# A change to a kernel

A Trainium2 kernel in raw Bass. Each change is traced through the code before it is run; then its result is given, and at the end why.

## The inputs

From the reference program:

~~~python
kernel_name = 'mk_conv_seq_d2_conv_nchw256_r2_6fe9de'
~~~

The reference program's inputs, by name, type and shape:

~~~text
x: float32 [8, 128, 32, 32]
L0_conv_norm_w: float32 [128]
L0_conv_norm_b: float32 [128]
L0_conv_wq: float32 [128, 128]
L0_conv_bq: float32 [128]
L0_conv_wk: float32 [128, 128]
L0_conv_bk: float32 [128]
L0_conv_wv: float32 [128, 128]
L0_conv_bv: float32 [128]
L0_conv_wp: float32 [128, 128]
L0_conv_bp: float32 [128]
L1_conv_w1: float32 [49, 32]
L1_conv_b1: float32 [32]
L1_conv_w2: float32 [32, 3]
L1_conv_b2: float32 [3]
L1_conv_wr: float32 [128, 128]
~~~

## The kernel

This version passes the check below. Parts that the changes do not touch are left out, as marked.

~~~python
from contextlib import ExitStack
import numpy as np
import concourse.bass as bass
from concourse import mybir
F32 = mybir.dt.float32
F32R = mybir.dt.float32r
ALU = mybir.AluOpType
ACT = mybir.ActivationFunctionType
AX = mybir.AxisListType
B, C, SIDE = 8, 128, 32
N = SIDE * SIDE
P = 128
HALF = 512
TILES = N // P
GROUPS = 16
GN_EPS = 1e-6
SCALE = float(C) ** -0.5
TAPS = 7
NK = TAPS * TAPS
KEPS = 1e-8
NZ = 7
CH = 16 * NZ
NF = (NK + 1) // 2
UA = 2 * CH + 2 * NF
UB = 4 * NZ
UR = UA + TILES * UB
UW = TILES * UA + UB
HID = 32
T_U1, T_U2, T_PR, T_EX, T_COS = 0, HALF, 2 * HALF, 2 * HALF + 2 * P, 2 * HALF + 2 * P + 2 * CH
T_END = T_COS + N
# ... lines 31 to 102 left out
M_EYE, M_AVG, M_MASK, M_SEL = 0, P, 2 * P, 2 * P + 16
M_XY = M_SEL + NF
M_ONES = M_XY + 2
M_MEAN = M_ONES + NK
M_TR = M_MEAN + 1
M_END = M_TR + NK
ML_P2, ML_P, ML_ABS, ML_BIG, ML_TINY, ML_RB = 0, 1, 3, 5, 6, 7
ML_S, ML_A, ML_SQ, ML_N2, ML_NR = 8, 10, 12, 14, 15
ML_M, ML_D, ML_GE, ML_SC, ML_SGN, ML_NN, ML_RN = 16, 17, 18, 20, 22, 23, 24
ML_UV, ML_LAM, ML_L2, ML_E, ML_K, ML_RS = 25, 27, 28, 29, 30, 31
GAM = 2 * NZ * CH
def attention_filter_kernel(nc, x, norm_w, norm_b, wq, bq, wk, bk, wv, bv, wp, bp, w1, b1, w2, b2,
# ... lines 115 to 117 left out
    with ExitStack() as ctx:
        def sb(name, shape, dt=F32):
            return ctx.enter_context(nc.sbuf_tensor(name, shape, dt))
        def sem(name):
            return ctx.enter_context(nc.semaphore(name))
        X = sb("X", [P, B * N])
        T = sb("T", [P, N])
        HNH, HNL = sb("HNH", [P, N], F32R), sb("HNL", [P, N], F32R)
        QH, QL = sb("QH", [P, N], F32R), sb("QL", [P, N], F32R)
        KH, KL = sb("KH", [P, N], F32R), sb("KL", [P, N], F32R)
        VH, VL = sb("VH", [P, TILES, P], F32R), sb("VL", [P, TILES, P], F32R)
        E = sb("E", [P, 4 * N])
        ETH = sb("ETH", [P, 2 * TILES * HALF], F32R)
        ETL = sb("ETL", [P, 2 * TILES * HALF], F32R)
        XTH, XTL = sb("XTH", [P, TILES, P], F32R), sb("XTL", [P, TILES, P], F32R)
        R = sb("R", [P, B * UR])
        ANH, ANL = sb("ANH", [P, UW], F32R), sb("ANL", [P, UW], F32R)
        SYN = sb("SYN", [P, T_END])
        MISC = sb("MISC", [P, M_END])
        WRAW = E[:, 0:5 * P].rearrange("p (i c) -> p i c", i=5)
        WT = E[:, 5 * P:9 * P].rearrange("p (i c) -> p i c", i=4)
        WPT = E[:, 9 * P:10 * P]
        WH, WL = sb("WH", [P, 4, P], F32R), sb("WL", [P, 4, P], F32R)
        VEC = sb("VEC", [P, 6])
        BQS, BVP = sb("BQS", [P, 1]), sb("BVP", [P, 1])
        STAT = sb("STAT", [P, B, 12])
        MV = sb("MV", [P, B, 2])
        GM, GD, GS = sb("GM", [P, B]), sb("GD", [P, B]), sb("GS", [P, B])
        GA, GB, GP = sb("GA", [P, B]), sb("GB", [P, B]), sb("GP", [P, 1])
        GP2, NR0 = sb("GP2", [P, 1]), sb("NR0", [P, 1])
        NMX, RS, RI = sb("NMX", [P, 2]), sb("RS", [P, 4]), sb("RI", [P, 4])
        W1, B1, W2 = sb("W1", [NK, HID]), sb("B1", [HID, 1]), sb("W2", [HID, 3])
        W2R, B2 = sb("W2R", [HID, 3, NK]), sb("B2", [NK, 3])
        C25, W1S, HIDV = sb("C25", [NF, B]), sb("W1S", [NF, HID]), sb("HIDV", [HID, B])
        ML = sb("ML", [NK, 33, B])
        MSQ, MS2 = T[:, 0:2 * B * NF], T[:, 2 * B * NF:3 * B * NF]
        MAB = T[:, 5 * P:5 * P + B * NF]
        K = sb("K", [NK, 2 * B])
        G3S = sb("G3S", [NK, P])
        PS = ctx.enter_context(nc.psum_tensor("PS", [P, 8 * HALF], F32))
        eye = MISC[:, M_EYE:M_EYE + P]
        avg = MISC[:, M_AVG:M_AVG + P]
        QI, KI, VI, RI_ = 0, 1, 2, 3
        def s_bank(t):
            return PS[:, (t % 2) * N:(t % 2 + 1) * N]
        def bank(i, n=HALF, parts=P):
            return PS[0:parts, i * HALF:i * HALF + n]
        ET_BANK, PV_BANK, MISC_BANK = 4, 6, 7
        at = [0]
        def carve(n):
            a = at[0]
            at[0] += n
            return ETH[:, a:a + n], ETL[:, a:a + n]
        SYH, SYL = carve(T_END)
        RTH, RTL = carve(4 * P)
        V3H, V3L = carve(P)
        VTH, VTL = carve(4 * P)
        GH, GL = carve(4 * CH)
        ZH, ZL = carve(N)
        KBH, KBL = carve(P)
        GAMS, GAM3S = E[0:NK, 0:GAM], E[0:NK, GAM:GAM + NK * NK]
        KHAT, KX, ZF, GF = E[:, 0:N], E[:, N:2 * N], E[:, 2 * N:3 * N], E[:, 3 * N:3 * N + 4 * CH]
        RST = T[:, 0:4 * P]
        R3S = T[0:NK, 4 * P:5 * P]
        GC = T[0:CH, 5 * P:5 * P + B * 4 * NZ]
        G3C = E[0:NK, 3 * N + 4 * CH:3 * N + 4 * CH + B * NK]
        names = """d_x0 d_xs d_w d_vec d_misc d_ana d_syn d_mlp d_gam d_out
            p_wt p_bvp p_w1s v_w1s a_root p_gn1 p_gn2 v_wt v_wpt v_wpv v_bvp v_bqs v_wl a_wh v_st v_gn g_gn a_ah g_al v_w2r
            v_t a_hh g_hl p_q a_qh v_ql p_k a_kh v_kl p_s v_mx a_exp v_ri g_scl p_tr a_hi v_lo
            p_pv v_x1 g_x1 p_xt a_xh v_xl p_v a_vh v_vl p_u a_ur
            v_m2 a_mag p_c25 v_c25 p_hid v_hid p_par v_ml v_n2 a_nr a_lam v_ex a_ex p_sum v_k p_kt p_g g_one v_g g_sl a_sh
            g_rst p_rt a_rth v_rtl p_r3 a_r3 v_g3s p_v3 a_v3h v_v3l v_gf a_gh v_gl p_vt a_vth v_vtl
            a_kbh v_kbl p_kh a_kh2 g_kx p_z v_z a_zh g_zl p_o v_o""".split()
        s = {n: sem(n) for n in names}
        block = ctx.enter_context(nc.Block())
        def passes(hi1, lo1, hi2, lo2):
            return ((hi1, hi2), (hi1, lo2), (lo1, hi2))
        def attention(run, eng):
            run(0, True, False, True)
            with eng.Fori(1, B - 1) as b:
                run(b, True, True, True)
            run(B - 1, True, True, False)
            run(B, False, True, False)
        def synthesis(first, step, eng):
            first()
            step(0, 3)
            with eng.Fori(1, B - 3) as i:
                step(i, 3)
            for i in range(B - 3, B):
                step(i, B - 1 - i)
        def is_later(n):
            return not isinstance(n, int) or n > 0
        @block.sync
        def _(sp):
            sp.dma_start(X[:, 0:N], x_v[0]).then_inc(s["d_x0"], 16)
            sp.dma_start(MISC[:], misc).then_inc(s["d_misc"], 16)
            for i, w in enumerate((wq, wk, wv, wp, wr)):
                sp.dma_start(WRAW[:, i, :], w).then_inc(s["d_w"], 16)
            for b in range(1, B):
                sp.dma_start(X[:, b * N:(b + 1) * N], x_v[b]).then_inc(s["d_xs"], 16)
            sp.dma_start(SYN[:], syn).then_inc(s["d_syn"], 16)
            sp.wait_ge(s["p_tr"], 2 * TILES * B)
            sp.dma_start(GAMS, gam).then_inc(s["d_gam"], 16)
            sp.dma_start(GAM3S, gam3).then_inc(s["d_gam"], 16)
            with sp.Fori(0, B) as b:
                sp.wait_ge(s["v_o"], 2 * b + 2)
                sp.dma_start(out_v[:, bass.ds(b, 1), :], X[:, bass.ds(b * N, N)])\
                    .then_inc(s["d_out"], 16)
            sp.wait_ge(s["d_out"], 16 * B)
        @block.tensor
        def _(pe):
            def mm(o, a, b_, start, stop):
                return pe.matmul(o, a, b_, start=start, stop=stop)
            pe.wait_ge(s["d_misc"], 16)
# ... lines 232 to 237 left out
            mm(bank(PV_BANK)[:, 0:P], WRAW[:, 2, :], WPT, True, True)
            mm(bank(PV_BANK)[:, P:P + 1], WPT, VEC[:, 4:5], True, True).then_inc(s["p_bvp"], 1)
            def group_norm(cols, n):
                lo, hi = cols
                pe.wait_ge(s["v_gn"], 6 * n + 1)
                mm(bank(PV_BANK)[:, 256:256 + hi - lo], avg, MV[:, lo:hi, 0], True, True)\
                    .then_inc(s["p_gn1"], 1)
                pe.wait_ge(s["v_gn"], 6 * n + 3)
                mm(bank(PV_BANK)[:, 288:288 + hi - lo], avg, GD[:, lo:hi], True, True)\
                    .then_inc(s["p_gn2"], 1)
            pe.wait_ge(s["v_bvp"], 1)
            group_norm((0, 1), 0)
            def project(w, bias_sem, base):
                for h in range(2):
                    o = PS[:, base + h * HALF:base + (h + 1) * HALF]
                    for n, (a, r) in enumerate(passes(WH[:, w, :], WL[:, w, :],
                                                      HNH[:, h * HALF:(h + 1) * HALF],
                                                      HNL[:, h * HALF:(h + 1) * HALF])):
                        ins = mm(o, a, r, n == 0, n == 2)
                    ins.then_inc(s[bias_sem], 1)
            def scores(b, t):
                q0 = slice(t * P, (t + 1) * P)
                for n, (a, r) in enumerate(passes(QH[:, q0], QL[:, q0], KH, KL)):
                    for h in range(2):
                        ins = mm(s_bank(t)[:, h * HALF:(h + 1) * HALF], a,
                                 r[:, h * HALF:(h + 1) * HALF], n == 0, n == 2)
                ins.then_inc(s["p_s"], 1)
            def transposes(b, t, after_first=True):
                pe.wait_ge(s["g_scl"], TILES * b + t + 1)
                for k in range(2):
                    if after_first:
                        pe.wait_ge(s["v_lo"], 2 * (TILES * b + t) + k - 1)
                    for j in range(4):
                        c0 = (t % 4) * N + (4 * k + j) * P
                        ins = pe.transpose(bank(ET_BANK + k)[:, j * P:(j + 1) * P],
                                           E[:, c0:c0 + P], eye)
                    ins.then_inc(s["p_tr"], 1)
            def values(b, h, c, first=False):
                if c == 0:
                    pe.wait_ge(s["v_lo"], 16 * b + 8 * h + 8)
                    if not first:
                        pe.wait_ge(s["v_x1"], 2 * b + h)
                if h == 0 and c == 0:
                    pe.wait_ge(s["v_vl"], 2 * b + 1)
                if h == 0 and c == 2:
                    pe.wait_ge(s["v_vl"], 2 * b + 2)
                for j in (2 * c, 2 * c + 1):
                    e0 = (h * TILES + j) * HALF
                    for n, (a, r) in enumerate(passes(VH[:, j, :], VL[:, j, :],
                                                      ETH[:, e0:e0 + HALF], ETL[:, e0:e0 + HALF])):
                        ins = mm(bank(PV_BANK), a, r, j == 0 and n == 0, j == TILES - 1 and n == 2)
                if c == 3:
                    ins.then_inc(s["p_pv"], 1)
            def x1_transposes(p, h):
                pe.wait_ge(s["v_x1"], 2 * p + h + 1)
                for j in range(4):
                    c0 = h * HALF + j * P
                    ins = pe.transpose(bank(MISC_BANK)[:, j * P:(j + 1) * P], T[:, c0:c0 + P], eye)
                ins.then_inc(s["p_xt"], 1)
            def project_v(b, h):
                for j in range(4):
                    t0 = (4 * h + j) * P
                    for n, (a, r) in enumerate(passes(HNH[:, t0:t0 + P], HNL[:, t0:t0 + P],
                                                      WH[:, VI, :], WL[:, VI, :])):
                        ins = mm(bank(MISC_BANK)[:, j * P:(j + 1) * P], a, r, n == 0, n == 2)
                ins.then_inc(s["p_v"], 1)
# ... lines 304 to 319 left out
            def image(b, cur, prev, nxt):
# ... lines 321 to 331 left out
                for t in range(TILES):
                    if cur:
# ... lines 334 to 341 left out
                        if t >= 2:
                            transposes(b, t - 2, after_first=prev or t > 2)
                    if prev:
                        if t == 0 and not cur:
                            transposes(p, 6)
                            values(p, 0, 2)
# ... lines 348 to 350 left out
                        if t == 2:
                            values(p, 1, 0)
                            if cur:
                                pe.wait_ge(s["a_ur"], b)
                            else:
# ... lines 356 to 358 left out
                            values(p, 1, 1)
                        if t == 4:
                            values(p, 1, 2)
                        if t == 5:
                            values(p, 1, 3)
                    if cur:
                        if t == 4:
                            if prev:
                                pe.wait_ge(s["v_xl"], 2 * p + 1)
                            project_v(b, 0)
                        if t == 5:
                            pe.wait_ge(s["v_vl"], 2 * b + 1)
                            project_v(b, 1)
                            if not prev:
                                group_norm((1, B), 1)
                    if t == 6:
                        if prev:
                            if cur:
                                pe.wait_ge(s["v_vl"], 2 * b + 2)
                            else:
                                pe.wait_ge(s["v_xl"], 2 * p + 1)
                            x1_transposes(p, 1)
                        if cur:
                            if not prev:
                                pe.wait_ge(s["v_gn"], 12)
                            values(b, 0, 0, first=not prev)
                    if t == 7:
                        if prev:
                            analysis(p)
                        if cur:
                            values(b, 0, 1)
            attention(image, pe)
            A, D = bank(6), bank(7)
            pe.wait_ge(s["v_x1"], 2 * B)
            pe.wait_ge(s["d_mlp"], 16 * 4)
            mm(A[0:NF, 128:128 + HID], MISC[0:NK, M_SEL:M_SEL + NF], W1[:], True, True)\
                .then_inc(s["p_w1s"], 1)
            pe.wait_ge(s["a_mag"], 1)
            for b in range(B):
                ins = mm(A[0:NF, b:b + 1], MAB[:, b * NF:(b + 1) * NF],
                         MISC[:, M_MEAN:M_MEAN + 1], True, True)
            ins.then_inc(s["p_c25"], 1)
            pe.wait_ge(s["v_c25"], 1)
            mm(D[0:HID, 0:B], W1S[:], C25[:], True, True).then_inc(s["p_hid"], 1)
            pe.wait_ge(s["v_hid"], 1)
            for j in range(3):
                ins = mm(A[0:NK, 32 + j * B:32 + (j + 1) * B], W2R[:, j, :], HIDV[:], True, True)
            ins.then_inc(s["p_par"], 1)
            def rt(n, again):
                pe.wait_ge(s["g_rst"], 2 * n + 2)
                if again:
                    pe.wait_ge(s["v_rtl"], n)
                for i in range(4):
                    ins = pe.transpose(bank(4)[0:CH, i * P:(i + 1) * P],
                                       RST[:, i * CH:(i + 1) * CH], eye)
                ins.then_inc(s["p_rt"], 1)
            def r3(n):
                pe.wait_ge(s["v_rtl"], n + 1)
                m = 0
                for c in range(2):
                    w = slice(T_PR + c * P, T_PR + (c + 1) * P)
                    d_ = slice((2 + c) * P, (3 + c) * P)
                    for a, r in passes(SYH[0:CH, w], SYL[0:CH, w], RTH[0:CH, d_], RTL[0:CH, d_]):
                        ins = mm(bank(5)[:, 0:P], a, r, m == 0, m == 5)
                        m += 1
                ins.then_inc(s["p_r3"], 1)
            def v3(n):
                pe.wait_ge(s["a_r3"], n + 1)
                pe.wait_ge(s["v_g3s"], n + 1)
                mm(bank(5)[:, P:2 * P], G3S[:], R3S, True, True).then_inc(s["p_v3"], 1)
            def vt(n):
                pe.wait_ge(s["v_v3l"], n + 1)
                pe.wait_ge(s["v_gl"], n + 1)
                for i in range(4):
# ... lines 433 to 435 left out
                    if i >= 2:
                        w = slice(T_EX + (i - 2) * CH, T_EX + (i - 1) * CH)
                        jobs += passes(SYH[0:NK, w], SYL[0:NK, w], V3H[0:NK, :], V3L[0:NK, :])
                    for m, (a, r) in enumerate(jobs):
                        ins = mm(bank(6)[0:CH, d_], a, r, m == 0, m == len(jobs) - 1)
                ins.then_inc(s["p_vt"], 1)
            def khat(n, h, again):
                if h == 0:
                    pe.wait_ge(s["v_kbl"], n + 1)
                if again:
                    pe.wait_ge(s["a_kh2"], 2 * n + h - 1)
                w = slice(T_COS + h * HALF, T_COS + (h + 1) * HALF)
                for m, (a, r) in enumerate(passes(KBH[0:NK, :], KBL[0:NK, :],
                                                  SYH[0:NK, w], SYL[0:NK, w])):
                    ins = mm(bank(2 + h), a, r, m == 0, m == 2)
                ins.then_inc(s["p_kh"], 1)
            def z(b, h):
                pe.wait_ge(s["v_vtl"], b + 1)
                jobs = []
                d_ = slice((2 + h) * P, (3 + h) * P)
                for a, r in passes(VTH[0:CH, d_], VTL[0:CH, d_], SYH[0:CH, T_U2:T_U2 + HALF],
                                   SYL[0:CH, T_U2:T_U2 + HALF]):
                    jobs.append((bank(h), a, r))
                w = slice(T_U1 + h * 256, T_U1 + (h + 1) * 256)
                grid = bank(h).rearrange("c (h w) -> c h w", w=SIDE)
                for i in range(2):
                    d_ = slice(i * P, (i + 1) * P)
                    for a, r in passes(VTH[0:CH, d_], VTL[0:CH, d_], SYH[0:CH, w], SYL[0:CH, w]):
                        jobs.append((grid[:, :, 16 * i:16 * (i + 1)], a,
                                     r.rearrange("c (h w) -> c h w", w=16)))
                for m, (o, a, r) in enumerate(jobs):
                    ins = mm(o, a, r, m == 0, m == len(jobs) - 1)
                ins.then_inc(s["p_z"], 1)
            def mix(b, h):
                pe.wait_ge(s["g_zl"], 2 * b + h + 1)
                if h == 1 or is_later(b):
                    pe.wait_ge(s["v_o"], 2 * b + h)
                d_ = slice(h * HALF, (h + 1) * HALF)
                for m, (a, r) in enumerate(passes(WH[:, RI_, :], WL[:, RI_, :], ZH[:, d_], ZL[:, d_])):
                    ins = mm(bank(7), a, r, m == 0, m == 2)
                ins.then_inc(s["p_o"], 1)
            def kernel_and_borders():
                pe.wait_ge(s["a_ex"], 1)
                mm(A[0:NK, 64:64 + B], MISC[0:NK, M_ONES:M_ONES + NK], ML[:, ML_K, :], True, True)\
                    .then_inc(s["p_sum"], 1)
                pe.wait_ge(s["v_k"], 1)
                pe.wait_ge(s["d_gam"], 32)
                mm(D[0:NK, 128:128 + B], MISC[0:NK, M_TR:M_TR + NK], K[:, 0:B], True, True)\
                    .then_inc(s["p_kt"], 1)
                for i in range(NK):
                    mm(bank(4)[0:NK, i * B:(i + 1) * B], GAM3S[:, i * NK:(i + 1) * NK],
                       K[:, 0:B], True, True)
                pe.wait_ge(s["v_k"], 2)
                pe.wait_ge(s["a_r3"], 1)
                for i in range(2 * NZ):
                    ins = mm(bank(5)[0:CH, i * 2 * B:(i + 1) * 2 * B],
                             GAMS[:, i * CH:(i + 1) * CH], K[:], True, True)
                ins.then_inc(s["p_g"], 1)
            def first():
                rt(0, False)
                r3(0)
                kernel_and_borders()
                khat(0, 0, False)
                pe.wait_ge(s["v_g"], 3)
                v3(0)
                khat(0, 1, False)
                vt(0)
                rt(1, True)
            def step(i, more):
                z(i, 0)
                z(i, 1)
                if more:
                    r3(i + 1)
                    khat(i + 1, 0, True)
                    v3(i + 1)
                    khat(i + 1, 1, True)
                mix(i, 0)
                if more:
                    vt(i + 1)
                mix(i, 1)
                if more > 1:
                    rt(i + 2, True)
            synthesis(first, step, pe)
        @block.scalar
        def _(act):
            for i, v in enumerate((norm_w, norm_b, bq, bk, bv, bp)):
                act.dma_start(VEC[:, i:i + 1], v.rearrange("(c a) -> c a", a=1))\
                    .then_inc(s["d_vec"], 16)
            act.dma_start(R[:, 0:UW], ana).then_inc(s["d_ana"], 16)
            act.dma_start(W1[:], w1).then_inc(s["d_mlp"], 16)
            act.dma_start(B1[:], b1.rearrange("(c a) -> c a", a=1)).then_inc(s["d_mlp"], 16)
            act.dma_start(W2[:], w2).then_inc(s["d_mlp"], 16)
            act.dma_start(B2[:], b2.rearrange("(a c) -> a c", a=1).broadcast_to([NK, 3]))\
                .then_inc(s["d_mlp"], 16)
            act.wait_ge(s["v_wpv"], 1)
            act.activation(WH[:], WT, ACT.Copy).then_inc(s["a_wh"], 1)
            def hn_hi(b):
                act.wait_ge(s["v_t"], b + 1)
                act.activation(HNH[:], T[:], ACT.Copy).then_inc(s["a_hh"], 1)
            hn_hi(0)
            act.wait_ge(s["d_ana"], 16)
            act.activation(ANH[:, 0:UA], R[:, 0:UA], ACT.Copy).then_inc(s["a_ur"], 1)
            act.activation(ANH[:, UA:UW], R[:, UA:UW], ACT.Copy).then_inc(s["a_ah"], 1)
            def project_hi(dst, base, bias, done, out_sem, b):
                for h in range(2):
                    act.wait_ge(s[done], 2 * b + h + 1)
                    act.activation(dst[:, h * HALF:(h + 1) * HALF],
                                   PS[:, base + h * HALF:base + (h + 1) * HALF], ACT.Identity,
                                   bias=bias).then_inc(s[out_sem], 1)
            def exp(b, t):
                act.wait_ge(s["v_mx"], TILES * b + t + 1)
                act.activation(E[:, (t % 4) * N:(t % 4 + 1) * N], s_bank(t), ACT.Exp,
                               bias=NMX[:, t % 2:t % 2 + 1],
                               accum_out=RS[:, t % 4:t % 4 + 1]).then_inc(s["a_exp"], 1)
            def et_hi(b, t):
                h, i = t // 4, t % 4
                et = ETH[:, :].rearrange("p (h j n) -> p h j n", h=2, j=TILES)
                for k in range(2):
                    act.wait_ge(s["p_tr"], 2 * (TILES * b + t) + k + 1)
                    act.activation(et[:, h, 4 * k:4 * k + 4, i * P:(i + 1) * P],
                                   bank(ET_BANK + k).rearrange("p (j n) -> p j n", j=4),
                                   ACT.Copy).then_inc(s["a_hi"], 1)
            def misc_hi(dst, done, n, out_sem):
                act.wait_ge(s[done], n)
                act.activation(dst, bank(MISC_BANK).rearrange("p (j n) -> p j n", j=4), ACT.Copy)\
                    .then_inc(s[out_sem], 1)
            def image(b, cur, prev, nxt):
                p = b - 1
                if not cur:
                    act.wait_ge(s["g_one"], 3)
                    act.activation(NR0[:], GP2[:], ACT.Sqrt).then_inc(s["a_root"], 1)
                if cur:
                    if not prev:
                        act.wait_ge(s["v_bqs"], 1)
                    project_hi(QH, 0, BQS[:, 0:1], "p_q", "a_qh", b)
                    project_hi(KH, N, VEC[:, 3:4], "p_k", "a_kh", b)
                for t in range(TILES):
                    if prev and t == 0:
                        et_hi(p, 6)
                    if cur and t >= 2:
                        et_hi(b, t - 2)
                    if prev and t == 1:
                        et_hi(p, 7)
                    if cur:
                        exp(b, t)
                    if nxt and t == TILES - 1:
                        hn_hi(b + 1)
                    if prev:
                        if t == 2:
                            misc_hi(XTH[:, 0:4, :], "p_xt", 2 * p + 1, "a_xh")
                    if cur:
                        if t == 4:
                            misc_hi(VH[:, 0:4, :], "p_v", 2 * b + 1, "a_vh")
                        if t == 5:
                            misc_hi(VH[:, 4:8, :], "p_v", 2 * b + 2, "a_vh")
                    if prev:
                        if t == 6:
                            misc_hi(XTH[:, 4:8, :], "p_xt", 2 * p + 2, "a_xh")
                        if t == 7:
                            act.wait_ge(s["p_u"], p + 1)
                            act.activation(R[:, bass.ds(p * UR, UR)], bank(MISC_BANK, UR), ACT.Copy)\
                                .then_inc(s["a_ur"], 1)
            attention(image, act)
            act.wait_ge(s["d_syn"], 16)
            act.wait_ge(s["v_x1"], 2 * B)
            act.activation(SYH, SYN[:], ACT.Copy).then_inc(s["a_sh"], 1)
            act.wait_ge(s["v_m2"], 2)
            act.activation(MAB, MS2, ACT.Sqrt).then_inc(s["a_mag"], 1)
            def k_hi(n):
                act.wait_ge(s["v_k"], 1)
                if is_later(n):
                    act.wait_ge(s["p_kh"], 2 * n)
                act.activation(KBH[0:NK, :], K[:, bass.ds(n, 1)].broadcast_to([NK, P]), ACT.Copy)\
                    .then_inc(s["a_kbh"], 1)
            def g_hi(n):
                act.wait_ge(s["v_gf"], n + 1)
                if is_later(n):
                    act.wait_ge(s["p_vt"], n)
                act.activation(GH[0:CH, :], GF[0:CH, :], ACT.Copy).then_inc(s["a_gh"], 1)
            def khat_copy(n, h):
                act.wait_ge(s["p_kh"], 2 * n + h + 1)
                if is_later(n):
                    act.wait_ge(s["g_kx"], 2 * n + h - 1)
                act.activation(KHAT[:, h * HALF:(h + 1) * HALF], bank(2 + h), ACT.Copy)\
                    .then_inc(s["a_kh2"], 1)
            def copy(dst, src, done, n, out_sem):
                act.wait_ge(s[done], n)
                act.activation(dst, src, ACT.Copy).then_inc(s[out_sem], 1)
            def z_hi(b, h):
                d_ = slice(h * HALF, (h + 1) * HALF)
                copy(ZH[:, d_], ZF[:, d_], "v_z", 2 * b + h + 1, "a_zh")
            def rt_hi(n):
                copy(RTH[0:CH, :], bank(4, HALF, CH), "p_rt", n + 1, "a_rth")
            def r3_copy(n):
                copy(R3S, bank(5, P, NK), "p_r3", n + 1, "a_r3")
            def v3_hi(n):
                copy(V3H[0:NK, :], PS[0:NK, 5 * HALF + P:5 * HALF + 2 * P], "p_v3", n + 1, "a_v3h")
            def vt_hi(n):
                copy(VTH[0:CH, :], bank(6, HALF, CH), "p_vt", n + 1, "a_vth")
            def roots():
                act.wait_ge(s["v_n2"], 1)
                act.activation(ML[:, ML_NR, :], ML[:, ML_N2, :], ACT.Sqrt).then_inc(s["a_nr"], 1)
                act.activation(ML[:, ML_LAM, :], ML[:, ML_P2, :], ACT.Exp).then_inc(s["a_lam"], 1)
            def first():
                rt_hi(0)
                roots()
                r3_copy(0)
                act.wait_ge(s["v_ex"], 1)
                act.activation(ML[:, ML_K, :], ML[:, ML_E, :], ACT.Exp, scale=-1.0)\
                    .then_inc(s["a_ex"], 1)
                k_hi(0)
                g_hi(0)
                khat_copy(0, 0)
                v3_hi(0)
                khat_copy(0, 1)
                k_hi(1)
                vt_hi(0)
            def step(i, more):
                if more:
                    rt_hi(i + 1)
                    g_hi(i + 1)
                z_hi(i, 0)
                z_hi(i, 1)
                if more:
                    r3_copy(i + 1)
                    khat_copy(i + 1, 0)
                    v3_hi(i + 1)
                    khat_copy(i + 1, 1)
                if more > 1:
                    k_hi(i + 2)
                if more:
                    vt_hi(i + 1)
            synthesis(first, step, act)
        @block.vector
        def _(dve):
            TT, TS, STT = dve.tensor_tensor, dve.tensor_scalar, dve.scalar_tensor_tensor
            def stats(b):
                for h in range(2):
                    dve.bn_stats(STAT[:, b, 6 * h:6 * h + 6],
                                 X[:, b * N + h * HALF:b * N + (h + 1) * HALF]).then_inc(s["v_st"], 1)
                dve.wait_ge(s["v_st"], 3 * b + 2)
                dve.bn_aggr(MV[:, b, :], STAT[:, b, :]).then_inc(s["v_st"], 1)
                dve.wait_ge(s["v_st"], 3 * b + 3)
            gn = [0]
            def gn_step(ins):
                gn[0] += 1
                ins.then_inc(s["v_gn"], 1)
                dve.wait_ge(s["v_gn"], gn[0])
            def group_norm_means(cols):
                lo, hi = cols
                gn_step(dve.tensor_copy(GM[:, lo:hi], MV[:, lo:hi, 0]))
            def group_norm(cols, n):
                lo, hi = cols
                w = hi - lo
                gm, gv = bank(PV_BANK)[:, 256:256 + w], bank(PV_BANK)[:, 288:288 + w]
                dve.wait_ge(s["p_gn1"], n + 1)
                gn_step(TT(GM[:, lo:hi], gm, MV[:, lo:hi, 0], ALU.subtract))
                TT(GS[:, lo:hi], GM[:, lo:hi], GM[:, lo:hi], ALU.mult).then_inc(s["v_st"], 1)
                dve.wait_ge(s["v_st"], 3 * B + 2 if n else 4)
                gn_step(TT(GD[:, lo:hi], GS[:, lo:hi], MV[:, lo:hi, 1], ALU.add))
                dve.wait_ge(s["p_gn2"], n + 1)
                gn_step(TS(GS[:, lo:hi], gv, GN_EPS, None, ALU.add))
                dve.wait_ge(s["g_gn"], n + 1)
                gn_step(TS(GA[:, lo:hi], GD[:, lo:hi], VEC[:, 0:1], None, ALU.mult))
                TT(GS[:, lo:hi], GM[:, lo:hi], MV[:, lo:hi, 0], ALU.add).then_inc(s["v_bqs"], 1)
                dve.wait_ge(s["v_bqs"], 2 + 2 * n)
                TT(GS[:, lo:hi], GS[:, lo:hi], GA[:, lo:hi], ALU.mult).then_inc(s["v_bqs"], 1)
                dve.wait_ge(s["v_bqs"], 3 + 2 * n)
                gn_step(TS(GB[:, lo:hi], GS[:, lo:hi], -1.0, VEC[:, 1:2], ALU.mult, ALU.add))
# ... lines 705 to 718 left out
            dve.wait_ge(s["p_bvp"], 1)
            dve.tensor_copy(WT[:, VI, :], bank(PV_BANK)[:, 0:P]).then_inc(s["v_wpv"], 1)
            dve.wait_ge(s["d_vec"], 16 * 6)
            TT(BVP[:], bank(PV_BANK)[:, P:P + 1], VEC[:, 5:6], ALU.add).then_inc(s["v_bvp"], 1)
            TS(BQS[:], VEC[:, 2:3], SCALE, None, ALU.mult).then_inc(s["v_bqs"], 1)
            group_norm((0, 1), 0)
            dve.wait_ge(s["a_wh"], 1)
            TT(WL[:], WT, WH[:].bitcast(F32), ALU.subtract).then_inc(s["v_wl"], 1)
            def hn(b):
                TS(T[:], X[:, bass.ds(b * N, N)], GA[:, bass.ds(b, 1)], GB[:, bass.ds(b, 1)],
                   ALU.mult, ALU.add).then_inc(s["v_t"], 1)
            hn(0)
            dve.wait_ge(s["v_bvp"], 1)
            def project_lo(dst, hi, base, bias, done, out_sem, b):
                for h in range(2):
                    d_ = slice(h * HALF, (h + 1) * HALF)
                    dve.wait_ge(s[done], 2 * b + h + 1)
                    STT(out=dst[:, d_], in0=PS[:, base + h * HALF:base + (h + 1) * HALF],
                        scalar=bias, in1=hi[:, d_].bitcast(F32), op0=ALU.add, op1=ALU.subtract)\
                        .then_inc(s[out_sem], 1)
            def row_max(b, t):
                dve.wait_ge(s["p_s"], TILES * b + t + 1)
                dve.tensor_reduce(NMX[:, t % 2:t % 2 + 1], s_bank(t), AX.X, ALU.max, negate=True)\
                    .then_inc(s["v_mx"], 1)
            def row_sum(b, t):
                dve.wait_ge(s["a_exp"], TILES * b + t + 1)
                dve.reciprocal(RI[:, t % 4:t % 4 + 1], RS[:, t % 4:t % 4 + 1])\
                    .then_inc(s["v_ri"], 1)
            def et_lo(b, t):
                h, i = t // 4, t % 4
                shape = dict(h=2, j=TILES)
                etl = ETL[:, :].rearrange("p (h j n) -> p h j n", **shape)
                eth = ETH[:, :].rearrange("p (h j n) -> p h j n", **shape)
                for k in range(2):
                    dve.wait_ge(s["a_hi"], 2 * (TILES * b + t) + k + 1)
                    part = (slice(None), h, slice(4 * k, 4 * k + 4), slice(i * P, (i + 1) * P))
                    TT(etl[part], bank(ET_BANK + k).rearrange("p (j n) -> p j n", j=4),
                       eth[part].bitcast(F32), ALU.subtract).then_inc(s["v_lo"], 1)
            def misc_lo(lo, hi, done, n, out_sem):
                dve.wait_ge(s[done], n)
                TT(lo, bank(MISC_BANK).rearrange("p (j n) -> p j n", j=4), hi.bitcast(F32),
                   ALU.subtract).then_inc(s[out_sem], 1)
            def residual(p, h):
                dve.wait_ge(s["p_pv"], 2 * p + h + 1)
                STT(out=T[:, h * HALF:(h + 1) * HALF], in0=bank(PV_BANK), scalar=BVP[:, 0:1],
                    in1=X[:, bass.ds(p * N + h * HALF, HALF)], op0=ALU.add, op1=ALU.add)\
                    .then_inc(s["v_x1"], 1)
            def image(b, cur, prev, nxt):
                p = b - 1
                if cur:
                    project_lo(QL, QH, 0, BQS[:, 0:1], "a_qh", "v_ql", b)
                    project_lo(KL, KH, N, VEC[:, 3:4], "a_kh", "v_kl", b)
                for t in range(TILES):
                    if prev and t == 0:
                        et_lo(p, 6)
                    if cur:
                        row_max(b, t)
                    if prev and t == 1:
                        et_lo(p, 7)
                    if cur and t >= 2:
                        et_lo(b, t - 2)
                    if cur:
                        if not prev and t in (1, 2, 3, 4):
                            if t == 1:
                                dve.wait_ge(s["d_xs"], 16 * (B - 1))
# ... lines 784 to 792 left out
                        row_sum(b, t)
                    if prev:
                        if t == 1:
                            residual(p, 0)
                        if t == 2:
                            misc_lo(XTL[:, 0:4, :], XTH[:, 0:4, :], "a_xh", 2 * p + 1, "v_xl")
                        if t == 5:
                            residual(p, 1)
                    if cur:
                        if t == 4:
                            misc_lo(VL[:, 0:4, :], VH[:, 0:4, :], "a_vh", 2 * b + 1, "v_vl")
                        if t == 5:
                            misc_lo(VL[:, 4:8, :], VH[:, 4:8, :], "a_vh", 2 * b + 2, "v_vl")
                            if not prev:
                                group_norm((1, B), 1)
                    if prev and t == 6:
                        misc_lo(XTL[:, 4:8, :], XTH[:, 4:8, :], "a_xh", 2 * p + 2, "v_xl")
            def stats_later(i):
                for h in range(2):
                    dve.bn_stats(STAT[:, i, 6 * h:6 * h + 6],
                                 X[:, i * N + h * HALF:i * N + (h + 1) * HALF])\
                        .then_inc(s["v_st"], 1)
                dve.wait_ge(s["v_st"], 3 * i + 3)
                dve.bn_aggr(MV[:, i, :], STAT[:, i, :]).then_inc(s["v_st"], 1)
                dve.wait_ge(s["v_st"], 3 * i + 4)
            attention(image, dve)
            A, D = bank(6), bank(7)
            dve.wait_ge(s["d_mlp"], 16 * 4)
            dve.tensor_copy(W2R[:], W2[:, :].rearrange("p (j a) -> p j a", a=1)
                            .broadcast_to([HID, 3, NK])).then_inc(s["v_w2r"], 1)
            dve.wait_ge(s["p_w1s"], 1)
            dve.tensor_copy(W1S[:], A[0:NF, 128:128 + HID]).then_inc(s["v_w1s"], 1)
            dve.wait_ge(s["a_ur"], B + 1)
            dve.wait_ge(s["g_x1"], 2 * B)
            fr = R[:, :].rearrange("p (b u) -> p b u", b=B)[:, :, 2 * CH:2 * CH + 2 * NF]
            sq = MSQ.rearrange("p (b u) -> p b u", b=B)
            TT(sq, fr, fr, ALU.mult).then_inc(s["v_m2"], 1)
            dve.wait_ge(s["v_m2"], 1)
            TT(MS2.rearrange("p (b u) -> p b u", b=B), sq[:, :, 0:NF], sq[:, :, NF:2 * NF], ALU.add)\
                .then_inc(s["v_m2"], 1)
            dve.wait_ge(s["p_c25"], 1)
            dve.tensor_copy(C25[:], A[0:NF, 0:B]).then_inc(s["v_c25"], 1)
            dve.wait_ge(s["p_hid"], 1)
            TS(HIDV[:], D[0:HID, 0:B], B1[:, 0:1], 0.0, ALU.add, ALU.max).then_inc(s["v_hid"], 1)
            ml = [0]
            def small(ins):
                ml[0] += 1
                ins.then_inc(s["v_ml"], 1)
            def settle():
                dve.wait_ge(s["v_ml"], ml[0])
            def m(i, n=1):
                return ML[:, i:i + n, :]
            def wide(i, n):
                return m(i).broadcast_to([NK, n, B])
            def params():
                dve.wait_ge(s["p_par"], 1)
                for j, row in enumerate((ML_P, ML_P + 1, ML_P2)):
                    small(TS(ML[:, row, :], A[0:NK, 32 + j * B:32 + (j + 1) * B], B2[:, j:j + 1],
                             None, ALU.add))
                settle()
            def mlp_kernel():
# ... lines 854 to 869 left out
                settle()
                TT(m(ML_N2), m(ML_SQ), m(ML_SQ + 1), ALU.add).then_inc(s["v_n2"], 1)
                small(TS(m(ML_GE), m(ML_S + 1), 0.0, None, ALU.is_lt))
                small(TS(m(ML_GE + 1), m(ML_S + 1), 0.0, None, ALU.is_ge))
# ... lines 874 to 909 left out
                settle()
                TT(m(ML_E), m(ML_UV), m(ML_UV + 1), ALU.add).then_inc(s["v_ex"], 1)
                dve.wait_ge(s["p_sum"], 1)
                small(TS(ML[:, ML_RS, :], A[0:NK, 64:64 + B], KEPS, None, ALU.add))
# ... lines 914 to 932 left out
            def lo(dst, full, hi, done, n, out_sem):
                dve.wait_ge(s[done], n)
                TT(dst, full, hi.bitcast(F32), ALU.subtract).then_inc(s[out_sem], 1)
            def g_full(n):
                if is_later(n):
                    dve.wait_ge(s["v_gl"], n)
                gc = GC[:, bass.ds(n * 4 * NZ, 4 * NZ)]
                TT(GF[0:CH, :].rearrange("p (c w q) -> p c w q", c=4, w=16),
                   gc.rearrange("p (c a q) -> p c a q", c=4, a=1).broadcast_to([CH, 4, 16, NZ]),
                   MISC[0:CH, M_MASK:M_MASK + 16].rearrange("p (c w q) -> p c w q", c=1, q=1)
                   .broadcast_to([CH, 4, 16, NZ]), ALU.mult).then_inc(s["v_gf"], 1)
            def g3_copy(n):
                if is_later(n):
                    dve.wait_ge(s["p_v3"], n)
                dve.tensor_copy(G3S[:, 0:NK], G3C[:, bass.ds(n * NK, NK)]).then_inc(s["v_g3s"], 1)
            def k_lo(n):
                lo(KBL[0:NK, :], K[:, bass.ds(n, 1)].broadcast_to([NK, P]), KBH[0:NK, :],
                   "a_kbh", n + 1, "v_kbl")
            def g_lo(n):
                dve.wait_ge(s["v_gf"], n + 1)
                lo(GL[0:CH, :], GF[0:CH, :], GH[0:CH, :], "a_gh", n + 1, "v_gl")
            def rt_lo(n):
                lo(RTL[0:CH, :], bank(4, HALF, CH), RTH[0:CH, :], "a_rth", n + 1, "v_rtl")
            def v3_lo(n):
                lo(V3L[0:NK, :], PS[0:NK, 5 * HALF + P:5 * HALF + 2 * P], V3H[0:NK, :],
                   "a_v3h", n + 1, "v_v3l")
            def vt_lo(n):
                lo(VTL[0:CH, :], bank(6, HALF, CH), VTH[0:CH, :], "a_vth", n + 1, "v_vtl")
            def z_sum(b, h):
                d_ = slice(h * HALF, (h + 1) * HALF)
                dve.wait_ge(s["p_z"], 2 * b + h + 1)
                dve.wait_ge(s["g_kx"], 2 * b + h + 1)
                if is_later(b):
                    dve.wait_ge(s["g_zl"], 2 * b + h - 1)
                TT(ZF[:, d_], bank(h), KX[:, d_], ALU.add).then_inc(s["v_z"], 1)
            def result(b, h):
                dve.wait_ge(s["p_o"], 2 * b + h + 1)
                xs = X[:, bass.ds(b * N + h * HALF, HALF)]
                TT(xs, bank(7), xs, ALU.add).then_inc(s["v_o"], 1)
            def first():
                params()
                rt_lo(0)
                mlp_kernel()
                k_lo(0)
                borders()
                g_full(0)
                g3_copy(0)
                g_lo(0)
                v3_lo(0)
                g_full(1)
                g3_copy(1)
                k_lo(1)
                vt_lo(0)
            def step(i, more):
                if more:
                    rt_lo(i + 1)
                z_sum(i, 0)
                z_sum(i, 1)
                if more:
                    g_lo(i + 1)
                    v3_lo(i + 1)
                if more > 1:
                    g_full(i + 2)
                result(i, 0)
                if more > 1:
                    g3_copy(i + 2)
                    k_lo(i + 2)
                if more:
                    vt_lo(i + 1)
                result(i, 1)
            synthesis(first, step, dve)
        @block.gpsimd
        def _(pool):
            TT = pool.tensor_tensor
            pool.memset(GP[:], -0.5).then_inc(s["g_one"], 1)
# ... lines 1008 to 1010 left out
            def rstd(cols, n):
                lo, hi = cols
                pool.wait_ge(s["v_gn"], 6 * n + 4)
                TT(GD[:, lo:hi], GS[:, lo:hi], GP[:, 0:1].broadcast_to([P, hi - lo]), ALU.pow)\
                    .then_inc(s["g_gn"], 1)
            def hn_lo(b):
                pool.wait_ge(s["a_hh"], b + 1)
                TT(HNL[:], T[:], HNH[:].bitcast(F32), ALU.subtract).then_inc(s["g_hl"], 1)
# ... lines 1019 to 1022 left out
            def scale(b, t):
                pool.wait_ge(s["v_ri"], TILES * b + t + 1)
                e = E[:, (t % 4) * N:(t % 4 + 1) * N]
                TT(e, e, RI[:, t % 4:t % 4 + 1].broadcast_to([P, N]), ALU.mult)\
                    .then_inc(s["g_scl"], 1)
            def keep_x1(p, h):
                pool.wait_ge(s["v_x1"], 2 * p + h + 1)
                pool.tensor_copy(X[:, bass.ds(p * N + h * HALF, HALF)],
                                 T[:, h * HALF:(h + 1) * HALF]).then_inc(s["g_x1"], 1)
            def image(b, cur, prev, nxt):
                p = b - 1
                for t in range(TILES):
# ... lines 1035 to 1044 left out
            attention(image, pool)
            pool.wait_ge(s["a_sh"], 1)
            TT(SYL, SYN[:], SYH.bitcast(F32), ALU.subtract).then_inc(s["g_sl"], 1)
            def rst(n):
                if is_later(n):
                    pool.wait_ge(s["p_rt"], n)
                else:
                    pool.wait_ge(s["a_mag"], 1)
                pool.tensor_copy(RST[:, 0:2 * CH], R[:, bass.ds(n * UR, 2 * CH)])\
                    .then_inc(s["g_rst"], 1)
                pool.tensor_copy(RST[:, 2 * CH:4 * CH], R[:, bass.ds(n * UR + UA, 2 * CH)])\
                    .then_inc(s["g_rst"], 1)
            def k_x1(n, h):
                d_ = slice(h * HALF, (h + 1) * HALF)
                pool.wait_ge(s["a_kh2"], 2 * n + h + 1)
                if is_later(n):
                    pool.wait_ge(s["v_z"], 2 * n + h - 1)
                TT(KX[:, d_], KHAT[:, d_], X[:, bass.ds(n * N + h * HALF, HALF)], ALU.mult)\
                    .then_inc(s["g_kx"], 1)
            def z_lo(b, h):
                d_ = slice(h * HALF, (h + 1) * HALF)
                pool.wait_ge(s["a_zh"], 2 * b + h + 1)
                TT(ZL[:, d_], ZF[:, d_], ZH[:, d_].bitcast(F32), ALU.subtract)\
                    .then_inc(s["g_zl"], 1)
            def first():
                rst(0)
                rst(1)
                k_x1(0, 0)
                k_x1(0, 1)
                rst(2)
            def step(i, more):
                z_lo(i, 0)
                z_lo(i, 1)
                if more:
                    k_x1(i + 1, 0)
                    k_x1(i + 1, 1)
                if more > 2:
                    rst(i + 3)
            synthesis(first, step, pool)
_ORDER = ["x", "L0_conv_norm_w", "L0_conv_norm_b", "L0_conv_wq", "L0_conv_bq", "L0_conv_wk",
          "L0_conv_bk", "L0_conv_wv", "L0_conv_bv", "L0_conv_wp", "L0_conv_bp", "L1_conv_w1",
          "L1_conv_b1", "L1_conv_w2", "L1_conv_b2", "L1_conv_wr"]
def kernel(**inputs):
# ... lines 1088 to 1093 left out
    for name, a in named:
        arrays[f"in_{name}"] = a
        args.append(nc.dram_tensor(f"in_{name}", a.shape, mybir.dt.from_np(a.dtype),
                                   kind="ExternalInput").ap())
    out = nc.dram_tensor("out_0", (B, C, SIDE, SIDE), F32, kind="ExternalOutput").ap()
# ... lines 1099 to 1102 left out
~~~

## The check

Each version is built for the chip and then run in the instruction-level simulator with its race detector on. The run must end, and the outputs must be finite and agree with the reference within bounds. A version can fail by a data race, a semaphore race, a deadlock, NaN or inf, wrong values, a read of memory that it has not written, or a refusal by the build. The simulator fills memory that was never written with NaN and refuses most reads of bytes that still belong to an earlier tile.

## Change 1, to the kernel above

~~~diff
--- before.py
+++ after.py
@@ -163,6 +163,7 @@
         def bank(i, n=HALF, parts=P):
             return PS[0:parts, i * HALF:i * HALF + n]
         ET_BANK, PV_BANK, MISC_BANK = 4, 6, 7
+        MIX_BANK = (7, 5)
         at = [0]
         def carve(n):
             a = at[0]
@@ -371,6 +372,10 @@
                             project_v(b, 1)
                             if not prev:
                                 group_norm((1, B), 1)
+                                pe.wait_ge(s["d_mlp"], 16 * 4)
+                                mm(bank(PV_BANK)[0:NF, 320:320 + HID],
+                                   MISC[0:NK, M_SEL:M_SEL + NF], W1[:], True, True)\
+                                    .then_inc(s["p_w1s"], 1)
                     if t == 6:
                         if prev:
                             if cur:
@@ -381,6 +386,7 @@
                         if cur:
                             if not prev:
                                 pe.wait_ge(s["v_gn"], 12)
+                                pe.wait_ge(s["v_w1s"], 1)
                             values(b, 0, 0, first=not prev)
                     if t == 7:
                         if prev:
@@ -389,10 +395,6 @@
                             values(b, 0, 1)
             attention(image, pe)
             A, D = bank(6), bank(7)
-            pe.wait_ge(s["v_x1"], 2 * B)
-            pe.wait_ge(s["d_mlp"], 16 * 4)
-            mm(A[0:NF, 128:128 + HID], MISC[0:NK, M_SEL:M_SEL + NF], W1[:], True, True)\
-                .then_inc(s["p_w1s"], 1)
             pe.wait_ge(s["a_mag"], 1)
             for b in range(B):
                 ins = mm(A[0:NF, b:b + 1], MAB[:, b * NF:(b + 1) * NF],
@@ -412,8 +414,10 @@
                     ins = pe.transpose(bank(4)[0:CH, i * P:(i + 1) * P],
                                        RST[:, i * CH:(i + 1) * CH], eye)
                 ins.then_inc(s["p_rt"], 1)
-            def r3(n):
+            def r3(n, mixed=True):
                 pe.wait_ge(s["v_rtl"], n + 1)
+                if mixed:
+                    pe.wait_ge(s["v_o"], 2 * n - 2)
                 m = 0
                 for c in range(2):
                     w = slice(T_PR + c * P, T_PR + (c + 1) * P)
@@ -468,11 +472,11 @@
                 ins.then_inc(s["p_z"], 1)
             def mix(b, h):
                 pe.wait_ge(s["g_zl"], 2 * b + h + 1)
-                if h == 1 or is_later(b):
-                    pe.wait_ge(s["v_o"], 2 * b + h)
+                if is_later(b):
+                    pe.wait_ge(s["v_o"], 2 * b + h - 1)
                 d_ = slice(h * HALF, (h + 1) * HALF)
                 for m, (a, r) in enumerate(passes(WH[:, RI_, :], WL[:, RI_, :], ZH[:, d_], ZL[:, d_])):
-                    ins = mm(bank(7), a, r, m == 0, m == 2)
+                    ins = mm(bank(MIX_BANK[h]), a, r, m == 0, m == 2)
                 ins.then_inc(s["p_o"], 1)
             def kernel_and_borders():
                 pe.wait_ge(s["a_ex"], 1)
@@ -493,7 +497,7 @@
                 ins.then_inc(s["p_g"], 1)
             def first():
                 rt(0, False)
-                r3(0)
+                r3(0, False)
                 kernel_and_borders()
                 khat(0, 0, False)
                 pe.wait_ge(s["v_g"], 3)
@@ -503,11 +507,12 @@
                 rt(1, True)
             def step(i, more):
                 z(i, 0)
+                if more:
+                    r3(i + 1, is_later(i))
                 z(i, 1)
                 if more:
-                    r3(i + 1)
+                    v3(i + 1)
                     khat(i + 1, 0, True)
-                    v3(i + 1)
                     khat(i + 1, 1, True)
                 mix(i, 0)
                 if more:
@@ -591,14 +596,14 @@
                     if prev:
                         if t == 6:
                             misc_hi(XTH[:, 4:8, :], "p_xt", 2 * p + 2, "a_xh")
+                            if not cur:
+                                act.wait_ge(s["d_syn"], 16)
+                                act.activation(SYH, SYN[:], ACT.Copy).then_inc(s["a_sh"], 1)
                         if t == 7:
                             act.wait_ge(s["p_u"], p + 1)
                             act.activation(R[:, bass.ds(p * UR, UR)], bank(MISC_BANK, UR), ACT.Copy)\
                                 .then_inc(s["a_ur"], 1)
             attention(image, act)
-            act.wait_ge(s["d_syn"], 16)
-            act.wait_ge(s["v_x1"], 2 * B)
-            act.activation(SYH, SYN[:], ACT.Copy).then_inc(s["a_sh"], 1)
             act.wait_ge(s["v_m2"], 2)
             act.activation(MAB, MS2, ACT.Sqrt).then_inc(s["a_mag"], 1)
             def k_hi(n):
@@ -654,12 +659,14 @@
                 if more:
                     rt_hi(i + 1)
                     g_hi(i + 1)
+                if more:
+                    r3_copy(i + 1)
                 z_hi(i, 0)
+                if more:
+                    v3_hi(i + 1)
                 z_hi(i, 1)
                 if more:
-                    r3_copy(i + 1)
                     khat_copy(i + 1, 0)
-                    v3_hi(i + 1)
                     khat_copy(i + 1, 1)
                 if more > 1:
                     k_hi(i + 2)
@@ -805,6 +812,12 @@
                             misc_lo(VL[:, 4:8, :], VH[:, 4:8, :], "a_vh", 2 * b + 2, "v_vl")
                             if not prev:
                                 group_norm((1, B), 1)
+                                dve.wait_ge(s["d_mlp"], 16 * 4)
+                                dve.tensor_copy(W2R[:], W2[:, :].rearrange("p (j a) -> p j a", a=1)
+                                                .broadcast_to([HID, 3, NK])).then_inc(s["v_w2r"], 1)
+                                dve.wait_ge(s["p_w1s"], 1)
+                                dve.tensor_copy(W1S[:], bank(PV_BANK)[0:NF, 320:320 + HID])\
+                                    .then_inc(s["v_w1s"], 1)
                     if prev and t == 6:
                         misc_lo(XTL[:, 4:8, :], XTH[:, 4:8, :], "a_xh", 2 * p + 2, "v_xl")
             def stats_later(i):
@@ -817,11 +830,6 @@
                 dve.wait_ge(s["v_st"], 3 * i + 4)
             attention(image, dve)
             A, D = bank(6), bank(7)
-            dve.wait_ge(s["d_mlp"], 16 * 4)
-            dve.tensor_copy(W2R[:], W2[:, :].rearrange("p (j a) -> p j a", a=1)
-                            .broadcast_to([HID, 3, NK])).then_inc(s["v_w2r"], 1)
-            dve.wait_ge(s["p_w1s"], 1)
-            dve.tensor_copy(W1S[:], A[0:NF, 128:128 + HID]).then_inc(s["v_w1s"], 1)
             dve.wait_ge(s["a_ur"], B + 1)
             dve.wait_ge(s["g_x1"], 2 * B)
             fr = R[:, :].rearrange("p (b u) -> p b u", b=B)[:, :, 2 * CH:2 * CH + 2 * NF]
@@ -968,7 +976,7 @@
             def result(b, h):
                 dve.wait_ge(s["p_o"], 2 * b + h + 1)
                 xs = X[:, bass.ds(b * N + h * HALF, HALF)]
-                TT(xs, bank(7), xs, ALU.add).then_inc(s["v_o"], 1)
+                TT(xs, bank(MIX_BANK[h]), xs, ALU.add).then_inc(s["v_o"], 1)
             def first():
                 params()
                 rt_lo(0)
@@ -987,9 +995,10 @@
                 if more:
                     rt_lo(i + 1)
                 z_sum(i, 0)
+                if more:
+                    g_lo(i + 1)
                 z_sum(i, 1)
                 if more:
-                    g_lo(i + 1)
                     v3_lo(i + 1)
                 if more > 1:
                     g_full(i + 2)
~~~

### Trace

1. Hunks, in order.
- `MIX_BANK = (7, 5)` is a new constant.
- PE, image 0, t=5: a W1 selection matmul into `bank(PV_BANK)[0:NF, 320:320 + HID]` (bank 6, partitions 0-24) increments p_w1s.
- PE, t=6: a wait on v_w1s.
- PE, after attention: the waits on v_x1 and d_mlp and the old W1 matmul go.
- `r3` gains a v_o wait.
- `mix` alternates banks 7 and 5 with a shifted v_o wait.
- `step` on PE: r3 moves between the two z calls, and v3 moves before khat.
- ACT: the SYH copy moves into the last image at t=6 without its v_x1 wait. `step` is reordered.
- DVE: the W2R and W1S copies move into image 0, t=5. `result` uses MIX_BANK. g_lo moves up.

2. Constant and operands. NF=25, HID=32, so columns 320-351 lie inside bank 6's 512 fp32. The W1 matmul has K=49, M=25 and N=32, fp32 into PSUM. Both operands are SBUF, MISC by d_misc and W1 by d_mlp. The ACT queue starts four d_mlp DMAs, so 64 means that all have landed. The operands are legal and written.

3. The new matmul against its neighbours on bank 6. PE runs `group_norm((1, B), 1)`:
- it waits v_gn ≥ 7 and writes 256:263, incrementing p_gn1 to 2;
- it waits v_gn ≥ 9 and writes 288:295, incrementing p_gn2 to 2;
- next comes `pe.wait_ge(s["d_mlp"], 16 * 4)`, then the W1 matmul into bank 6.

DVE, for n=1:
- it waits p_gn1 ≥ 2 and reads gm (v_gn 8), then the GD step gives v_gn 9;
- `dve.wait_ge(s["p_gn2"], n + 1)` passes, then `gn_step(TS(GS[:, lo:hi], gv, GN_EPS, None, ALU.add))` reads gv, bank 6 columns 288:295, partitions 0-127, and gives v_gn 10.

Question: what orders that TS read with the W1 write? DVE's read needs only the gn2 matmul. PE's write needs d_mlp, whose loads were issued at the start. PE does not wait v_gn ≥ 10 before it. The nearest such wait, `pe.wait_ge(s["v_gn"], 12)`, stands at t=6, after the matmul. DVE waits p_w1s only after the whole group_norm. So neither side orders the other.

The columns are disjoint, 288:295 against 320:352, but the bank is the same and partitions 0-24 are shared. The Trainium skill's PSUM page states that a TensorE write and a VectorE read in the same bank and quadrant at once raise a collision even at disjoint columns, and that the guard must be by bank and quadrant. The hardware does not arbitrate. The pair starts almost together, because p_gn2's increment releases DVE just as PE issues W1. This is an unordered PSUM bank conflict.

4. Does the passing code keep bank order here? gn2 after gn1's read is ordered by v_gn ≥ 9, which follows the gm read's v_gn 8. The old W1 write to A came after PE's v_x1 wait for the last residual, and the next write to A came after a_mag, itself behind the W1S copy on DVE. The new write therefore drops an order that was there.

5. The rest of that W1 path. values(0,0,0) writes all of bank 6 after v_w1s ≥ 1, which is after the W1S copy. `W1S` is later read by PE, which has already met v_w1s. W2R is read for p_par behind v_hid, incremented far later by DVE than the W2R copy. PE's group_norm and DVE's run in matching order, so there is no cycle. Only the gv read is unordered.

6. SYH move. T_END = 1024+256+224+1024 = 2528, so SYH covers ETH columns 0-2527, tiles h=0, j=0..4. Last readers: values(7,0,*). ACT's preceding misc_hi waits p_xt ≥ 16. x1_transposes(7,1) waits v_x1 ≥ 16, and residual(7,1) waits p_pv ≥ 16, so every values matmul has completed. SYN by d_syn ≥ 16. Pool still waits a_sh before it writes SYL over ETL. This closes on `pe.wait_ge(s["v_x1"], 2 * p + h + 1)`.

7. Waits removed after attention. PE's v_x1 ≥ 16 was already taken in x1_transposes(7,1). DVE's write of MSQ over T waits a_ur ≥ 9 (1 + 8) and g_x1 ≥ 16. a_ur 9 follows analysis(7), behind the last x1 transposes. Nothing is lost there.

8. mix(0,1): the last users of bank 5 in `first` are p_g (PE waits v_g ≥ 3 before v3) and v3(0), whose readers finish by v_v3l ≥ 1, waited in vt(0). In step 0, r3(1) and v3(1) come first. vt(1) waits v_v3l ≥ 2, which follows a_v3h, and only then mix(0,1) writes. Middle, i=3: r3(4) waits v_o ≥ 6, which is result(2,1), reading bank 5. mix(3,0) waits v_o ≥ 5, which is result(2,0), reading bank 7. mix(3,1) waits v_o ≥ 6. Last, i=7: v3(7) was read before vt(7) in step 6, and the waits are 13 and 14. r3(1, False) rests on vt(0)'s wait v_v3l ≥ 1. Bank 5 is ordered.

9. Cycles in `step`. PE r3(i+1) needs v_rtl i+2, which DVE gives from rt_lo first in its step, after ACT's rt_hi. ACT r3_copy then feeds v3, and ACT's z_hi(i,0) needs only z(i,0) and g_kx. g_lo(i+1) needs a_gh, issued before r3_copy on ACT. v3_hi follows z_hi(i,0), and v3 needs a_r3 and v_g3s i+2 from the previous trip. khat(i+1) needs v_kbl i+2, also from the previous trip. khat_copy comes after z_hi(i,1), whose z(i,1) is issued before v3. mix(i,0) needs only g_zl. No cycle appears.

10. Overwrites after reordering. R3S is rewritten after p_r3, which PE gives behind v3(n-1). V3H is rewritten after p_v3, behind vt(n-1). G3S waits p_v3. These hold. The left-out lines (among them borders, mlp_kernel, analysis) do not hold the PE or DVE sequence of step 3, which is printed in full.

11. Weighing. The one fault is in image 0: PE's W1 write to bank 6 and DVE's read of gv in bank 6, with nothing between them. It holds on every schedule as a missing order and is met before any of the synthesis changes. Values would likely stay right if only bytes mattered, since the columns differ, so a detector blind to banks would let it go. The forecast is a data race by PSUM bank conflict.

Verdict before the run: it fails with a data race (chance of passing: 14 in 100).

### Result

The version failed with a data race.

~~~text
PsumBankConflict: PSUM bank conflict (core 0): DVE READ(PS) and the earlier PE WRITE(PS) both use PSUM bank 6, partitions 0-31, and nothing orders them: the earlier instruction is PE instruction #115 and engine DVE is only synchronized with PE instructions through #114.
Prior Instruction I-238 :  PE Matmult wait:S[d_mlp]>=64 out=[dt.float32@PS_set+3392:[[4096, 25], [1, 32]]] in=[dt.float32@W1_set:[[32, 49], [1, 32]], dt.float32@MISC_set+272:[[398, 49], [1, 25]]] start_tensor_calc=True stop_tensor_calc=True tile_size=(64, 32) tile_position=(0, 0)  update:S[p_w1s]++1
Current Instruction I-2212 : DVE TensorScalarPtr wait:S[p_gn2]>=2 out=[dt.float32@GS_set+1:[[8, 128], [1, 7]]] in=[dt.float32@PS_set+3360:[[4096, 128], [1, 7]], 0.000001] op0=AluOpType.add reverse0=False op1=AluOpType.bypass reverse1=False apply_transpose=False is_tensor_scalar_addr=False is_scalar_tensor_tensor=False is_tensor_tensor_scan=False negate_second_output=False  update:S[v_gn]++1
~~~

## Trying a fix

Step 3 already found this fault. PE instruction #115, the `d_mlp`>=64 matmul at PS+3392, writes bank 6 column 320; DVE's `gv` read at PS+3360, column 288, waits only for `p_gn2`>=2, so it knows PE through #114. PE must wait for that read's own increment, `v_gn` 10.

~~~diff
--- before.py
+++ after.py
@@ -373,4 +373,5 @@
                             if not prev:
                                 group_norm((1, B), 1)
+                                pe.wait_ge(s["v_gn"], 10)
                                 pe.wait_ge(s["d_mlp"], 16 * 4)
                                 mm(bank(PV_BANK)[0:NF, 320:320 + HID],
~~~

The `gv` read itself raises `v_gn` to 10, the count `rstd` also takes as 6 * n + 4, so the W1 write follows both group norm reads. DVE needs only the already issued `p_gn2` to get there, so no cycle arises, and increments 11 and 12 come later from DVE. The early stop hid the `SYH` move and the bank 5 sharing; recounting their waits shows both ordered. Left-out lines remain the main risk. Chance of passing: 88 in 100.

The patched version passed the check.

The run confirms that the added wait cures the conflict; the reordered synthesis and the `SYH` move also passed in it, though the version was not run on a chip. It gives up the overlap of the W1 matmul with the `gv` read. "PE must wait for that read's own increment" is too narrow: 11 or 12 holds too, so the t=6 wait on 12, moved up before the matmul, would also serve.

## Why change 1 failed

The rule, from the Trainium skill's PSUM page, is to guard PSUM by bank and quadrant, not by address. Before the change PE's wait for `v_gn` 12 at t=6 stood between the `gv` read and any later bank 6 write; the selection matmul came after attention. On trn2 the page measured such a write and read at disjoint columns raising PSUM_COLLISION and wrong reads, so a chip is exposed if they overlap in time.

The trace in hindsight. The forecast was right, and step 3 decided it.

Two phrases in step 9 are false. The first is "mix(i,0) needs only g_zl." From i=1 on, `mix` also waits v_o ≥ 2i-1 for h=0, as step 8 itself has it for i=3. That value comes from result(i-1,0) in the previous trip. The second is that z_hi(i,0) "needs only z(i,0) and g_kx": from i=1 on, the `z_sum` that feeds it also waits g_zl ≥ 2i-1, which z_lo(i-1,0) gives in the previous trip. The finding of no cycle stands.

The patched version keeps the reordered synthesis and the `SYH` move, and the check raised no objection to what steps 6 to 10 found ordered. Step 10 sets the left-out lines aside rather than resting on them.

To carry over. When a matmul is moved behind another group's last matmul in the same PSUM bank, check that waits, direct or through other engines, order it against the other engine's read of that bank and quadrant, even where the columns are disjoint.
